# A change to a kernel

A Trainium2 kernel in raw Bass. Each change is traced through the code before it is run; then its result is given, and at the end why.

## The inputs

From the reference program:

~~~python
kernel_name = 'mk_recurrent_d2_jaxref_r4_c12e85'
~~~

The reference program's inputs, by name, type and shape:

~~~text
L0_attn_x: float32 [8, 512, 256]
L0_attn_Wq: float32 [256, 256]
L0_attn_Wk: float32 [256, 256]
L0_attn_Wv: float32 [256, 256]
L0_attn_norm_w: float32 [8, 32]
L0_attn_Wo: float32 [256, 256]
L0_attn_bo: float32 [256]
L0_attn_diff_weight: float32 []
L0_ffn_w_route: float32 [8, 256]
L0_ffn_compress: float32 [16, 256]
L0_ffn_routed: float32 [8, 256, 16]
L1_attn_W_in: float32 [3072, 256]
L1_attn_b_in: float32 [3072]
L1_attn_k_dist_emb: float32 [11, 64]
L1_attn_v_dist_emb: float32 [11, 64]
L1_attn_W_out: float32 [256, 1024]
L1_attn_b_out: float32 [256]
L1_ffn_theta: float32 [256, 256]
L1_ffn_phi: float32 [256, 256]
L1_ffn_theta_noise: float32 [256, 256]
L1_ffn_phi_noise: float32 [256, 256]
~~~

## The kernel

This version passes the check below. Parts that the changes do not touch are left out, as marked.

~~~python
from contextlib import ExitStack
import numpy as np
import concourse.bass as bass
from concourse import mybir
F32 = mybir.dt.float32
F32R = mybir.dt.float32r
I32 = mybir.dt.int32
ALU = mybir.AluOpType
ACT = mybir.ActivationFunctionType
X = mybir.AxisListType.X
P = 128
B, S, E = 8, 512, 256
KC = E // P
QT = S // P
# ... lines 15 to 18 left out
HG = 4
HALF = 4
UNITS = 16
NE, R = 8, 16
WCAT = E + NE + R
# ... lines 24 to 26 left out
PAIRS = 2
SUMS = PAIRS * HALF
# ... lines 29 to 32 left out
LAG = 2
SCALE0 = float(F0) ** -0.5
EPS32 = float(np.finfo(np.float32).eps)
H1 = 16
D1 = 64
HP = H1 // 2
NREL = 8
NS = 64
NT1 = S // NS
TOK = NS * B
TT = TOK // P
BLK = 32
# ... lines 45 to 51 left out
def stand_alone(eng, passed):
    eng.sem_inc(passed, 1)
def over_batches(eng, body, before=1, after=1):
# ... lines 55 to 77 left out
def layer0_jobs(b):
# ... lines 79 to 81 left out
    for slot, (kind, shift, k) in zip(SLOTS, JOBS):
# ... lines 83 to 85 left out
        jobs.append((slot, kind, HALF * b + shift if by_half else b + shift, k))
# ... lines 87 to 94 stand in the diff
ROOM = 16384
class Shared:
    def __init__(self, nc, ctx):
        def sb(name, shape, dt=F32):
            return ctx.enter_context(nc.sbuf_tensor(name, shape, dt))
        def rooms(*shapes):
            parts, at = [], 0
            for shape in shapes:
                size = int(np.prod(shape))
                part = room[:, at:at + size]
                names = "abc"[:len(shape)]
                if len(shape) > 1:
                    part = part.rearrange(f"p ({' '.join(names)}) -> p {' '.join(names)}",
                                          **{n: d for n, d in zip(names[:-1], shape[:-1])})
                parts.append(part)
# ... lines 110 to 119 stand in the diff
        self.kdb = self.ot[:, 6, 0:HP * 2 * NREL].rearrange("p (h c) -> p h c", h=HP)
# ... lines 121 to 168 stand in the diff
            return ctx.enter_context(nc.sbuf_tensor(name, shape, dt))
        def bank(name):
            return ctx.enter_context(nc.psum_tensor(name, [P, 512], F32))
        def sem(name):
            return ctx.enter_context(nc.semaphore(name))
# ... lines 174 to 183 left out
        pick = sb("pick", [P, HALF, BLK])
        mhalf = sb("mhalf", [P, QT])
        xb, xn = shared.xb, shared.xn
        stat, mv = sb("stat", [P, QT, 6]), sb("mv", [P, QT, 2])
        veps, rstd = sb("veps", [P, QT]), sb("rstd", [P, QT])
        negm, nmr = sb("negm", [P, QT]), sb("nmr", [P, QT])
# ... lines 190 to 197 stand in the diff
        mh, ml = sb("mh", [HG * QT, P], F32R), sb("ml", [HG * QT, P], F32R)
        probs = shared.probs
        sums = shared.sums
        wqk = sums[:, 0, 0:2, :].rearrange("p a (k n) -> p a k n", k=HALF)
        at = shared.at
# ... lines 203 to 206 left out
        ot = sb("ot", [P, KC, S])
# ... lines 208 to 210 left out
        th, sg = sb("th", [P, QT, E]), sb("sg", [P, 2, QT, E])
        s_, g_ = sg[:, 0, :, :], sg[:, 1, :, :]
        an = sg[:, :, :, :].rearrange("p a b (s h e) -> p (a b s) h e", s=2, h=HG).rearrange(
            "p (t s) h e -> p t s h e", t=QT)
        xr, x1o = sb("xr", [P, QT, E]), sb("x1o", [P, 2, E])
# ... lines 216 to 218 left out
        d_bank = bank("d_bank")
        misc = bank("misc0")
        first_banks = (a_bank, d_bank, misc, t_bank[0], t_bank[1])
        last_banks = (misc, s_bank[0], s_bank[1], s_bank[2], t_bank[0], t_bank[1])
# ... lines 223 to 225 left out
        m.w_load = sem("w_load0")
        m.wsplit = sem("wsplit0")
        m.x_load = sem("x_load0")
# ... lines 229 to 235 left out
        m.xt_psum = sem("xt_psum0")
        m.xt_high = sem("xt_high0")
        m.xt_low = sem("xt_low0")
# ... lines 239 to 254 left out
        m.exp_done = sem("exp_done0")
        m.a_done = sem("a_done0")
        m.d_done = sem("d_done0")
        m.a_evac = sem("a_evac0")
        m.d_evac = sem("d_evac0")
        m.td_psum = sem("td_psum0")
        m.recip_ok = sem("recip_ok0")
        m.ta_psum = sem("ta_psum0")
        m.an_ok = sem("an_ok0")
        m.o_ok = sem("o_ok0")
        m.ss_ok = sem("ss_ok0")
        m.ms_ok = sem("ms_ok0")
        m.rms_ok = sem("rms_ok0")
        m.ot_psum = sem("ot_psum0")
        m.ot_evac = sem("ot_evac0")
        m.prod_ok = sem("prod_ok0")
        m.ones = sem("ones0")
# ... lines 272 to 279 left out
        m.zt_evac = sem("zt_evac0")
# ... lines 281 to 283 left out
        m.wf_gate = sem("wf_gate0")
# ... lines 285 to 302 stand in the diff
# ... lines 303 to 305 left out
        def _(sp):
# ... lines 307 to 338 left out
            def load_x(b):
                wait(sp, m.xn_ok, QT * b)
                stand_alone(sp, m.sp_passed)
                sp.dma_start(xb[:, :, :], io["x"][b].rearrange("(t p) c -> p t c", p=P)).then_inc(m.x_load, 16)
            def load_residual(b):
                wait(sp, m.x1_ok, QT * b)
                stand_alone(sp, m.sp_passed)
                sp.dma_start(xr[:, :, :], io["x"][b].rearrange("(t p) c -> p t c", p=P)).then_inc(m.xr_load, 16)
# ... lines 347 to 353 stand in the diff
                park_parts(i)
                if i == 2:
# ... lines 356 to 365 stand in the diff
                            if not (isinstance(b, int) and b >= B - 2):
# ... lines 367 to 388 left out
# ... lines 389 to 402 stand in the diff
            def job(kind, i, k, bank):
# ... lines 404 to 432 left out
                if kind == "TA":
                    pe.wait_ge(m.a_evac, HALF * (i + 1))
                    for hf in range(HALF):
# ... lines 436 to 442 stand in the diff
                if kind == "ZT":
# ... lines 444 to 470 left out
            def value_step(b, hf, c):
                y = HALF * b + hf
                hg = hf // 2
                if c == 0:
                    wait(pe, m.a_evac, y)
                if hf == 0:
                    pe.wait_ge(m.v_ok, QT * b + c + 1)
                pe.wait_ge(m.exp_done, UNITS * y + 4 * c + 4)
                for h in range(HG):
                    mm = pe.matmul(a_bank[BLK * h:BLK * h + BLK, :],
# ... lines 481 to 488 stand in the diff
                for h in range(HG):
                    mm = pe.matmul(d_bank[BLK * h:BLK * h + BLK, :], pick[:, hf, :], sums[:, pair, h, :],
                                   start=first, stop=last)
                mm.then_inc(m.d_done, 1)
            prev = None
            def side(kind, i, k):
                nonlocal prev
                wait(pe, *drained(*prev))
                job(kind, i, k, misc)
                prev = (kind, i, 0 if kind in ("PROJ", "M") else k)
# ... lines 499 to 519 left out
            def body(b):
# ... lines 521 to 526 left out
                for hf in range(HALF):
                    for w in range(UNITS):
# ... lines 529 to 533 left out
                        if w % 4 == 3:
                            step = 4 * hf + w // 4 - LAG
                            if step >= 0:
# ... lines 537 to 542 stand in the diff
                                denominators(b, hf - 1, pair)
                            elif not (isinstance(b, int) and b < 1):
                                denominators(b - 1, HALF - 1, pair)
                        for (jh, jw), kind, i, k in jobs:
# ... lines 547 to 562 stand in the diff
                job(kind, i, k, last_banks[n % len(last_banks)])
        @block.scalar
        def _(act):
# ... lines 566 to 575 left out
            def side(kind, i, k, bank=misc):
# ... lines 577 to 592 left out
                if kind == "M":
                    act.wait_ge(m.m_psum, i + 1)
                    wait(act, m.m_placed, 16 * MROWS * i)
                    act.activation(mh[:, :], bank[0:HG * QT, 0:P], ACT.Copy).then_inc(m.m_high, 1)
                if kind == "DEV":
                    act.wait_ge(m.d_done, SUMS * (i + 1))
# ... lines 599 to 605 stand in the diff
                    act.activation(th[:, k, :], o[:, k, :], ACT.Square, accum_out=ss[:, k:k + 1]).then_inc(m.ss_ok, 1)
                if kind == "OT":
                    act.wait_ge(m.ot_psum, KC * i + k + 1)
# ... lines 609 to 627 left out
            def values_out(y, hf):
                act.wait_ge(m.a_done, 4 * (y + 1))
                if hf % 2:
# ... lines 631 to 636 stand in the diff
            act.wait_ge(m.fold, 5)
            def body(b):
                first = isinstance(b, int) and b < 1
                jobs = layer0_jobs(b)
                for hf in range(HALF):
                    for w in range(UNITS):
# ... lines 643 to 654 left out
                        for (jh, jw), kind, i, k in jobs:
                            if (jh, jw) == (hf, w):
                                side(kind, i, k)
# ... lines 658 to 673 stand in the diff
                    dve.bn_stats(stat[:, t, :], xb[:, t, :]).then_inc(m.stats, 1)
# ... lines 675 to 789 left out
            def body(b):
# ... lines 791 to 793 left out
                for hf in range(HALF):
                    for w in range(UNITS):
# ... lines 796 to 798 left out
                        if not (isinstance(b, int) and b >= B - 2):
                            for n in range(2):
                                if (hf, w) == STATS[n]:
# ... lines 802 to 818 stand in the diff
# ... lines 819 to 828 left out
            def add_pair(b, hf, pair):
                pool.wait_ge(m.exp_done, UNITS * (HALF * b + hf) + 8 * (pair + 1))
                wait(pool, m.d_done, SUMS * b + PAIRS * hf + pair - 1)
                for h in range(HG):
                    add = pool.tensor_tensor(sums[:, pair, h, :], probs[:, 2 * pair, h, :], probs[:, 2 * pair + 1, h, :],
                                             ALU.add)
                add.then_inc(m.sum_ok, 1)
            def add_maps(b):
                pool.wait_ge(m.an_ok, QT * (b + 1))
                wait(pool, m.ot_psum, KC * b)
                wait(pool, m.ss_ok, QT * b)
# ... lines 840 to 845 stand in the diff
                pool.tensor_tensor(z[:, :, :, :], gt[:, 6, :, :].unsqueeze(3).to_broadcast([P, QT, NE, R]),
                                   lc[:, :, NE:NE + R].unsqueeze(2).to_broadcast([P, QT, NE, R]),
                                   ALU.mult).then_inc(m.z_ok, 1)
# ... lines 849 to 876 left out
            def body(b):
# ... lines 878 to 894 left out
                add_pair(b, 2, 1)
# ... lines 896 to 910 stand in the diff
def layer1_steps():
    steps = [("V", k) for k in range(2 * TT)] + [("Q", 0), ("K", 0)]
    for hp in range(HP):
# ... lines 914 to 923 left out
def layer1(nc, io, shared, x1_dram, out):
    with ExitStack() as ctx:
        def sb(name, shape, dt=F32):
            return ctx.enter_context(nc.sbuf_tensor(name, shape, dt))
        def banks(name, n=1):
# ... lines 929 to 948 stand in the diff
        xt_h, xt_l = sb("xt_h1", [P, KC, TOK], F32R), sb("xt_l1", [P, KC, TOK], F32R)
        qt, kt = sb("qt", [P, 2, TOK]), shared.kt
# ... lines 951 to 954 left out
        ot = shared.ot
# ... lines 956 to 959 left out
# ... lines 960 to 988 stand in the diff
        m.rstd_ok = sem("rstd_ok1")
        m.xn_ok = sem("xn_ok1")
        m.xt_psum = sem("xt_psum1")
        m.xt_high = sem("xt_high1")
        m.xt_low = sem("xt_low1")
# ... lines 994 to 998 left out
        m.v_psum = sem("v_psum1")
        m.v_ok = sem("v_ok1")
# ... lines 1001 to 1036 left out
        m.pe_passed = sem("pe_passed1")
        m.stored = (m.stored_even, m.stored_odd)
# ... lines 1039 to 1042 left out
                    "PD": (m.pdt_ok, i + 1)}[kind]
# ... lines 1044 to 1050 stand in the diff
            def rows(i):
                return x1_dram.rearrange("n s c -> (n s) c").rearrange("(i t p) c -> i p t c", t=TT, p=P)[i]
            def load_x(i):
# ... lines 1054 to 1069 stand in the diff
                    stand_alone(sp, m.sp_passed)
                    sp.dma_start(o_rows[i, W_ORDER[t]], so[:, t % 2, :]).then_inc(m.stored[t % 2], 16)
# ... lines 1072 to 1075 left out
        def _(pe):
# ... lines 1077 to 1087 left out
            def transposes(i, kc, bank=misc):
                pe.wait_ge(m.xn_ok, i + 1)
                if bank is misc:
                    misc_free()
                for t in range(TT):
                    mm = pe.transpose(bank[:, t * P:(t + 1) * P], xn[:, t, kc * P:(kc + 1) * P], ident[:, :])
                mm.then_inc(m.xt_psum, 1)
                if bank is misc:
                    prev_misc[0] = ("XT", i, kc)
            def free_pr(i, kind, k):
                n = through_pr.index((kind, k))
                if n >= 2:
                    wait(pe, *drained(through_pr[n - 2][0], i, through_pr[n - 2][1]))
# ... lines 1101 to 1120 stand in the diff
                last = isinstance(i, int) and i >= NT1 - 1
# ... lines 1122 to 1129 left out
                mm.then_inc(m.r_psum, 1)
                prev_misc[0] = ("R", i, 0)
# ... lines 1132 to 1142 stand in the diff
# ... lines 1143 to 1207 left out
                              start=False, stop=True).then_inc(m.w_psum, 1)
# ... lines 1209 to 1224 stand in the diff
                    wait(act, m.qk_psum, 2 * HP * i)
# ... lines 1226 to 1228 left out
                act.activation(xt[:, kc, :], bank[:, :], ACT.Copy)
# ... lines 1230 to 1239 stand in the diff
                act.activation(ex[:, k % 2, :, :, :], sc[:, k % 2, :, :, :], ACT.Exp, scale=D1 ** -0.5).then_inc(m.ex_ok, 1)
            def body(i):
# ... lines 1242 to 1248 stand in the diff
                        if k == 0:
                            wait(act, m.o_psum, HP * i)
                        c = 512 * (k % 2)
                        act.activation(v[:, k // 2, c:c + 512], pr[:, through_pr.index(("V", k)) % 2, :],
# ... lines 1253 to 1258 stand in the diff
                        bank = pr[:, through_pr.index((kind, k)) % 2, :]
                        act.activation((qt, kt)[side][:, k % 2, :], bank, ACT.Identity,
                                       bias=bqkv[:, HP * side + k:HP * side + k + 1]).then_inc(m.qk_ok, 1)
# ... lines 1262 to 1285 left out
                act.activation(pdt[:, :], misc[:, :], ACT.Copy).then_inc(m.pdt_ok, 1)
            over_batches(act, body)
# ... lines 1288 to 1294 stand in the diff
                    dve.bn_stats(stat[:, t, :], xb[:, t, :]).then_inc(m.stats, 1)
                dve.wait_ge(m.stats, TT * (i + 1))
                wait(dve, m.veps_ok, i)
                stand_alone(dve, m.dve_passed)
                for t in range(TT):
                    dve.bn_aggr(mv[:, t, :], stat[:, t, :]).then_inc(m.aggr, 1)
# ... lines 1301 to 1394 left out
            def gate_output(i, n):
                t = W_ORDER[n]
                dve.wait_ge(m.so_ok, TT * i + n + 1)
                dve.scalar_tensor_tensor(so[:, n % 2, :], so[:, n % 2, :], 0.5, q2[:, t, :], op0=ALU.mult,
                                         op1=ALU.mult).then_inc(m.sg_ok, 1)
                dve.wait_ge(m.sg_ok, TT * i + n + 1)
# ... lines 1401 to 1424 stand in the diff
                last = isinstance(i, int) and i >= NT1 - 1
# ... lines 1426 to 1460 left out
        def _(pool):
# ... lines 1462 to 1468 stand in the diff
# ... lines 1469 to 1478 left out
            def weigh(i, k):
                pool.wait_ge(m.rc_ok, HP * i + k + 1)
                pool.tensor_tensor(ex[:, k % 2, :, :, :], ex[:, k % 2, :, :, :],
# ... lines 1482 to 1488 stand in the diff
# ... lines 1489 to 1516 left out
    kdx = np.zeros((2, D1, 2, NREL), np.float32)
    vdx = np.zeros((2, D1, HP, H1, NREL), np.float32)
    for h in range(2):
        kdx[h, :, h, :] = kd.T
        for hp in range(HP):
# ... lines 1522 to 1542 left out
    pick = np.zeros((P, HALF, BLK), np.float32)
# ... lines 1544 to 1562 left out
        shared = Shared(nc, ctx)
# ... lines 1564 to 1570 left out
    arrays, io = {}, []
# ... lines 1572 to 1580 left out
~~~

## The check

Each version is built for the chip and then run in the instruction-level simulator with its race detector on. The run must end, and the outputs must be finite and agree with the reference within bounds. A version can fail by a data race, a semaphore race, a deadlock, NaN or inf, wrong values, a read of memory that it has not written, or a refusal by the build. The simulator fills memory that was never written with NaN and refuses most reads of bytes that still belong to an earlier tile. The race detector takes semaphore waits and drains, with what follows from them, as order. Queue order serves between TensorE's matmuls and transposes, except in the row-tile case below; on another engine it does not order a compute instruction's write after an earlier compute instruction's read, whatever the distance. It also counts as data races, when nothing orders them, two engines on one PSUM bank and 32-partition quadrant, reads included; two matmuls from different row tiles of one tiling mode into one bank and quadrant; and two Pool instructions in which different Q7 cores both read or both write the same 16 partitions, the cores being counted from each operand's start partition. A wait on an engine's compute instruction covers its earlier compute instructions. Most reads of SBUF or PSUM bytes last written under another tensor's name are refused, padding included.

## Change 1, to the kernel above

~~~diff
--- before.py
+++ after.py
@@ -87,8 +87,11 @@
     return jobs
 FIRST_JOBS = [("XT", 0, 0), ("XT", 0, 1), ("PROJ", 0, 0), ("PROJ", 1, 0), ("V", 0, 0), ("V", 0, 1),
               ("PROJ", 2, 0), ("M", 0, 0)]
-LAST_JOBS = [("TD", B - 1, 0)] + [("TA", B - 1, t) for t in range(QT)] + [("OT", B - 1, 0), ("OT", B - 1, 1),
-             ("ZT", B - 1, 0)] + [("WF", B - 1, t) for t in range(QT)]
+LAST_JOBS = [("ZT", B - 1, 0), ("TA", B - 1, 0), ("TA", B - 1, 1), ("TD", B - 1, 0), ("TA", B - 1, 2), ("TA", B - 1, 3),
+             ("OT", B - 1, 0), ("OT", B - 1, 1)] + [("WF", B - 1, t) for t in range(QT)]
+TRIG = tuple((1, w) for w in (0, 1, 2, 3, 4, 8, 9, 10)) + tuple((2, w) for w in (0, 1, 2, 3, 8, 9, 10))
+WIN_PIECES = 8
+WIN_BATCHES = (1, B - 2)
 TWO_PI = (6.28125, 0.0019350051879882812, 3.019916050561733e-07)
 ROUND = 1.5 * 2.0 ** 23
 PI_BELOW = 3.1415925
@@ -110,10 +113,15 @@
                 at += size
             assert at == ROOM
             return parts
+        room_at = -(-nc.sbuf_base // 32) * 32
         room = sb("room", [P, ROOM])
+        sb("stacks", [P, 2 * HALF * HG // 2 * S])
+        assert nc.sbuf_base == room_at + 4 * (ROOM + 2 * HALF * HG // 2 * S)
+        def at(name, shape, dt, offset):
+            return nc.alloc_sbuf_tensor_at(name, shape, dt, offset=offset)[(slice(None),) * len(shape)]
         self.probs, self.sums, self.at, self.xb, self.xn = rooms(
             (4, HG, S), (2, HG, S), (HALF, S), (QT, E), (QT, E))
-        self.work, self.ot, self.q2, self.th, self.wout, self.sq, self.kt = rooms(
+        self.low, self.ot, self.q2, self.th, self.wout, self.sq, self.kt = rooms(
             (KC * 3 * H1 * D1,), (HP, TOK), (TT, E), (TT, E), (HP, E), (2, 2 * E), (2, TOK))
         self.wqn = self.ot[:, 0:4, :].rearrange("p a b -> p (a b)").rearrange("p (h c) -> p h c", h=HP)
         self.vdx = self.ot[:, 4:6, :].rearrange("p a b -> p (a b)").rearrange("p (h c) -> p h c", h=HP)
@@ -121,48 +129,86 @@
         self.ones = self.ot[:, 7, 0:P]
         halves = [part[:, i, :].rearrange("p (k n) -> p k n", k=KC) for part in (self.sq, self.kt) for i in range(2)]
         self.ang, self.turns = halves[0::2], halves[1::2]
-        self.noise = (self.q2[:, 0:KC, :], self.th[:, 0:KC, :])
         self.ident = sb("ident", [P, P])
         self.bqkv = sb("bqkv", [P, 3 * HP])
         self.apart = sb("apart", [P, BLK])
         self.own = sb("own", [P, NREL])
         self.kdx = sb("kdx", [P, 2, NREL])
+        self.win = sb("win", [P, KC, 3 * H1 * D1])
+        self.work = self.win[:, :, :].rearrange("p k n -> p (k n)")
+        wide = KC * 3 * H1 * D1
+        stacks_at = room_at + 4 * ROOM
+        slot = 4 * HG // 2 * S
+        self.qst = [at(f"qst{i}", [P, HG // 2, S], F32R, stacks_at + 2 * i * slot) for i in range(HALF)]
+        self.kst = [at(f"kst{i}", [P, HG // 2, S], F32R, stacks_at + (2 * i + 1) * slot) for i in range(HALF)]
+        assert 4 * wide == 2 * (HALF - 1) * slot
+        self.win_l = at("win_l", [P, KC, 3 * H1 * D1], F32R, room_at)
+        self.win_h = at("win_h", [P, KC, 3 * H1 * D1], F32R, stacks_at)
+        self.cs_h = at("cs_h", [P, KC, 2 * E], F32R, stacks_at + 4 * wide)
+        self.xb1 = at("xb1", [P, TT, E], F32, stacks_at + 4 * (wide + 2 * KC * E))
+        self.gk = sb("gk", [P, KC, H1, NREL])
+        self.halfpi = sb("halfpi", [P, 1])
+        self.consts = ctx.enter_context(nc.semaphore("consts1"))
+        self.w_high = ctx.enter_context(nc.semaphore("w_high1"))
+        self.w_low = ctx.enter_context(nc.semaphore("w_low1"))
+        self.g_psum = ctx.enter_context(nc.semaphore("g_psum1"))
+        self.g_ok = ctx.enter_context(nc.semaphore("g_ok1"))
+        self.sin_ok = ctx.enter_context(nc.semaphore("sin_ok1"))
+        self.cs_high = ctx.enter_context(nc.semaphore("cs_high1"))
+        self.x_load = ctx.enter_context(nc.semaphore("x_load1"))
+        self.x1_stored_even = ctx.enter_context(nc.semaphore("x1_stored_even"))
+        self.x1_stored_odd = ctx.enter_context(nc.semaphore("x1_stored_odd"))
+        self.x1_stored_first = ctx.enter_context(nc.semaphore("x1_stored_first"))
+        self.k_load = ctx.enter_context(nc.semaphore("k_load1"))
         self.w_load = ctx.enter_context(nc.semaphore("w_load1"))
         self.b_load = ctx.enter_context(nc.semaphore("b_load1"))
         self.theta_load = ctx.enter_context(nc.semaphore("theta_load1"))
         self.trig = ctx.enter_context(nc.semaphore("trig1"))
-    B_LOADS, THETA_LOADS = 8, 4
+    B_LOADS, K_LOADS, THETA_LOADS = 3, 4, 4
+    def load_weights(self, sp, io, n):
+        cols = slice(n * 3 * H1 * D1 // WIN_PIECES, (n + 1) * 3 * H1 * D1 // WIN_PIECES)
+        sp.dma_start(self.win[:, :, cols],
+                     io["win"].rearrange("(k p) n -> p k n", p=P)[:, :, cols]).then_inc(self.w_load, 16)
+    def load_angles(self, sp, io):
+        for dst, name in ((self.ang[0], "theta"), (self.turns[0], "theta_noise"), (self.ang[1], "phi"),
+                          (self.turns[1], "phi_noise")):
+            sp.dma_start(dst, io[name].rearrange("(k p) n -> p k n", p=P)).then_inc(self.theta_load, 16)
+        for dst, src in ((self.kdx[:, :, :], io["kdx"]), (self.bqkv[:, :], io["bqkv"]),
+                         (self.apart[:, :], io["apart"]), (self.own[:, :], io["own"])):
+            sp.dma_start(dst, src).then_inc(self.k_load, 16)
     def load_first(self, sp, io):
-        for dst, name in ((self.ang[0], "theta"), (self.noise[0], "theta_noise"), (self.ang[1], "phi"),
-                          (self.noise[1], "phi_noise")):
-            sp.dma_start(dst, io[name].rearrange("(k p) n -> p k n", p=P)).then_inc(self.theta_load, 16)
-        sp.dma_start(self.work.rearrange("p (k n) -> p k n", k=KC),
-                     io["win"].rearrange("(k p) n -> p k n", p=P)).then_inc(self.w_load, 16)
-        for dst, src in (
-                (self.wqn, io["wqn"].rearrange("(h p) c -> p h c", p=P)), (self.vdx, io["vdx"]),
-                (self.kdx[:, :, :], io["kdx"]), (self.bqkv[:, :], io["bqkv"]), (self.apart[:, :], io["apart"]),
-                (self.own[:, :], io["own"]), (self.ones, io["ones"])):
-            sp.dma_start(dst, src).then_inc(self.b_load, 16)
+        sp.dma_start(self.wqn, io["wqn"].rearrange("(h p) c -> p h c", p=P)).then_inc(self.b_load, 16)
     def load_last(self, sp, io):
-        sp.dma_start(self.wout, io["wout"].rearrange("(h p) c -> p h c", p=P)).then_inc(self.b_load, 16)
-    def less_turns(self, dve, a):
+        for dst, src in ((self.ones, io["ones"]), (self.vdx, io["vdx"]),
+                         (self.wout, io["wout"].rearrange("(h p) c -> p h c", p=P))):
+            sp.dma_start(dst, src).then_inc(self.k_load, 16)
+    def load_tokens(self, sp, x1_dram):
+        sp.dma_start(self.xb1, x1_dram.rearrange("n s c -> (n s) c").rearrange("(i t p) c -> i p t c", t=TT, p=P)[0]
+                     ).then_inc(self.x_load, 16)
+    def less_turns(self, dve, step):
+        a, op = step // 8, step % 8
         ang, turns = self.ang[a], self.turns[a]
-        if a == 0:
+        if step == 0:
             dve.wait_ge(self.theta_load, 16 * self.THETA_LOADS)
-        n = 8 * a
-        dve.tensor_tensor(ang, ang, self.noise[a], ALU.add).then_inc(self.trig, 1)
-        dve.wait_ge(self.trig, n + 1)
-        dve.tensor_scalar(turns, ang, float(1 / (2 * np.pi)), ROUND, ALU.mult, ALU.add).then_inc(self.trig, 1)
-        dve.wait_ge(self.trig, n + 2)
-        dve.tensor_scalar(turns, turns, ROUND, None, ALU.subtract).then_inc(self.trig, 1)
-        dve.wait_ge(self.trig, n + 3)
-        for i, c in enumerate(TWO_PI):
-            dve.scalar_tensor_tensor(ang, turns, -c, ang, op0=ALU.mult, op1=ALU.add).then_inc(self.trig, 1)
-            dve.wait_ge(self.trig, n + 4 + i)
-        dve.tensor_scalar(ang, ang, PI_BELOW, -PI_BELOW, ALU.min, ALU.max).then_inc(self.trig, 1)
-        if a == 0:
-            dve.wait_ge(self.trig, n + 7)
+        elif op:
+            dve.wait_ge(self.trig, step)
+        if op == 0:
+            dve.tensor_tensor(ang, ang, turns, ALU.add).then_inc(self.trig, 1)
+        if op == 1:
+            dve.tensor_scalar(turns, ang, float(1 / (2 * np.pi)), ROUND, ALU.mult, ALU.add).then_inc(self.trig, 1)
+        if op == 2:
+            dve.tensor_scalar(turns, turns, ROUND, None, ALU.subtract).then_inc(self.trig, 1)
+        if 3 <= op < 6:
+            dve.scalar_tensor_tensor(ang, turns, -TWO_PI[op - 3], ang, op0=ALU.mult, op1=ALU.add).then_inc(self.trig, 1)
+        if op == 6:
+            dve.tensor_scalar(ang, ang, PI_BELOW, -PI_BELOW, ALU.min, ALU.max).then_inc(self.trig, 1)
+        if op == 7:
             dve.scalar_tensor_tensor(turns, ang, -1.0, ang, op0=ALU.mult, op1=ALU.max).then_inc(self.trig, 1)
+    def low_weights(self, dve, n, part):
+        dve.wait_ge(self.w_high, n + 1)
+        cols = slice(part * H1 * D1, (part + 1) * H1 * D1)
+        dve.tensor_tensor(self.win_l[:, :, cols], self.win[:, :, cols],
+                          self.win_h[:, :, cols].bitcast(F32), ALU.subtract).then_inc(self.w_low, 1)
 def layer0(nc, io, io1, shared, x1_dram):
     with ExitStack() as ctx:
         def sb(name, shape, dt=F32):
@@ -190,8 +236,7 @@
         xt = sb("xt", [P, KC, S])
         xt_h, xt_l = sb("xt_h", [P, KC, S], F32R), sb("xt_l", [P, KC, S], F32R)
         qk_h, qk_l = sb("qk_h", [P, S], F32R), sb("qk_l", [P, S], F32R)
-        qst = [sb(f"qst{i}", [P, HG // 2, S], F32R) for i in range(HALF)]
-        kst = [sb(f"kst{i}", [P, HG // 2, S], F32R) for i in range(HALF)]
+        qst, kst = shared.qst, shared.kst
         v = sb("v", [P, QT, E])
         lc = sb("lc", [P, QT, NE + R])
         negmax = sb("negmax", [P, 2, HG, QT])
@@ -285,18 +330,18 @@
         m.sg_ok = sem("sg_ok0")
         m.xr_load = sem("xr_load0")
         m.x1_ok = sem("x1_ok0")
-        m.x1_stored_even = sem("x1_stored_even0")
-        m.x1_stored_odd = sem("x1_stored_odd0")
+        m.x1_stored_even, m.x1_stored_odd = shared.x1_stored_even, shared.x1_stored_odd
         m.sp_passed = sem("sp_passed0")
         m.dve_passed = sem("dve_passed0")
         m.pool_passed = sem("pool_passed0")
+        m.pe_passed = sem("pe_passed0")
         m.x1_stored = (m.x1_stored_even, m.x1_stored_odd)
         def x1_tile(b, t):
-            return o[:, t, :] if isinstance(b, int) and b >= B - 1 else x1o[:, t % 2, :]
+            return shared.q2[:, t, :] if isinstance(b, int) and b >= B - 1 else x1o[:, t % 2, :]
         def drained(kind, i, k):
             return {"XT": (m.xt_low, KC * i + k + 1), "PROJ": (m.qk_low, i + 1), "V": (m.lc_ok, QT * i + k + 1),
                     "M": (m.m_low, i + 1), "TD": (m.recip_ok, i + 1), "TA": (m.an_ok, QT * i + k + 1),
-                    "OT": (m.ot_evac, KC * i + k + 1), "ZT": (m.zt_evac, i + 1),
+                    "GK": (shared.g_ok, 1), "OT": (m.ot_evac, KC * i + k + 1), "ZT": (m.zt_evac, i + 1),
                     "WF": (m.wf_gate, QT * i + k + 1)}[kind]
         LOADS = 10
         GATES = 17
@@ -347,7 +392,8 @@
             def store_x1(b, t):
                 sp.wait_ge(m.x1_ok, QT * b + t + 1)
                 stand_alone(sp, m.sp_passed)
-                sp.dma_start(x1_dram[t * P:(t + 1) * P, b, :], x1_tile(b, t)).then_inc(m.x1_stored[t % 2], 16)
+                stored = shared.x1_stored_first if isinstance(b, int) and (b, t) == (B - 1, 0) else m.x1_stored[t % 2]
+                sp.dma_start(x1_dram[t * P:(t + 1) * P, b, :], x1_tile(b, t)).then_inc(stored, 16)
             sp.wait_ge(m.ones, HALF)
             load_x(1)
             for i in range(3):
@@ -356,10 +402,15 @@
                     place_max(0, 0)
                 fill_stacks(i, i)
             def body(b):
+                if isinstance(b, int) and b >= B - 1:
+                    sp.wait_ge(m.xt_psum, KC * B)
+                    shared.load_angles(sp, io1)
                 for hf, v_, kind, i, k in slots(b):
                     if kind == "PROJ":
                         park_parts(i)
                         fill_stacks(i, k)
+                        if isinstance(b, int) and b in WIN_BATCHES:
+                            shared.load_weights(sp, io1, HALF * WIN_BATCHES.index(b) + hf)
                     if kind == "M":
                         place_max(i, k)
                         if hf == 0:
@@ -389,14 +440,16 @@
             load_residual(B - 1)
             sp.wait_ge(m.a_done, 16 * B)
             sp.wait_ge(m.d_done, SUMS * B)
-            sp.wait_ge(m.xt_psum, KC * B)
             shared.load_first(sp, io1)
             sp.wait_ge(m.ta_psum, QT * B)
             shared.load_last(sp, io1)
-            for t in range(QT):
+            for t in range(2):
                 store_x1(B - 1, t)
-            for stored in m.x1_stored:
-                sp.wait_ge(stored, 16 * B * QT // 2)
+            sp.wait_ge(shared.x1_stored_even, 16 * (QT // 2) * (B - 1))
+            sp.wait_ge(shared.x1_stored_first, 16)
+            shared.load_tokens(sp, x1_dram)
+            for t in range(2, QT):
+                store_x1(B - 1, t)
         @block.tensor
         def _(pe):
             pe.wait_ge(m.w_load, 16 * LOADS)
@@ -436,7 +489,7 @@
                         mm = pe.transpose(bank[:, hf * P:(hf + 1) * P], at[:, hf, k * P:(k + 1) * P], ident[:, :])
                     mm.then_inc(m.ta_psum, 1)
                 if kind == "OT":
-                    pe.wait_ge(m.o_ok, i + 1)
+                    pe.wait_ge(m.o_ok, B - 1 + QT if isinstance(i, int) and i >= B - 1 else i + 1)
                     for t in range(QT):
                         mm = pe.transpose(bank[:, t * P:(t + 1) * P], o[:, t, k * P:(k + 1) * P], ident[:, :])
                     mm.then_inc(m.ot_psum, 1)
@@ -481,8 +534,18 @@
                                    v[:, c, hg * P + h * DH0:hg * P + (h + 1) * DH0], probs[:, c, h, :],
                                    start=(c == 0), stop=(c == 3))
                 mm.then_inc(m.a_done, 1)
+            def last_denominators(c):
+                pe.wait_ge(m.exp_done, HALF * UNITS * B - UNITS + 4 * c + 4)
+                for h in range(HG):
+                    mm = pe.matmul(d_bank[BLK * h:BLK * h + BLK, :], pick[:, HALF - 1, :], probs[:, c, h, :],
+                                   start=False, stop=(c == 3))
+                if c % 2:
+                    mm.then_inc(m.d_done, 1)
+                else:
+                    stand_alone(pe, m.pe_passed)
             def denominators(b, hf, pair):
-                first, last = (hf, pair) == (0, 0), (hf, pair) == (HALF - 1, PAIRS - 1)
+                first = (hf, pair) == (0, 0)
+                last = (hf, pair) == (HALF - 1, PAIRS - 1) and not (isinstance(b, int) and b >= B - 1)
                 if first:
                     wait(pe, m.d_evac, b)
                 pe.wait_ge(m.sum_ok, SUMS * b + PAIRS * hf + pair + 1)
@@ -537,6 +600,10 @@
                                 value_step(b, step // 4, step % 4)
                             elif not (isinstance(b, int) and b < 1):
                                 value_step(b - 1, (step + 16) // 4, (step + 16) % 4)
+                            if last and hf == HALF - 1 and w >= 7:
+                                last_denominators(w // 4 - 1)
+                            if last and (hf, w) == (HALF - 1, UNITS - 1):
+                                value_step(b, hf, 2)
                         if w in SUM_STEPS:
                             pair = SUM_STEPS.index(w)
                             if hf:
@@ -547,16 +614,25 @@
                             if (jh, jw) == (hf, w):
                                 side(kind, i, (3, 0, 1, 2)[hf] if kind == "PROJ" else k)
             over_batches(pe, body, 2, 2)
-            for step in range(16 - LAG, 16):
-                value_step(B - 1, step // 4, step % 4)
-            for pair in range(PAIRS):
-                denominators(B - 1, HALF - 1, pair)
+            last_denominators(3)
+            value_step(B - 1, HALF - 1, 3)
             wait(pe, *drained(*prev))
             pe.wait_ge(m.max_done, B * HALF * UNITS)
             pe.wait_ge(m.exp_done, B * HALF * UNITS)
             for n, (kind, i, k) in enumerate(LAST_JOBS):
                 if n >= len(last_banks):
                     pe.wait_ge(*drained(*LAST_JOBS[n - len(last_banks)]))
+                if (kind, k) == ("OT", 0):
+                    pe.wait_ge(m.td_psum, B)
+                    pe.wait_ge(m.d_evac, B)
+                    pe.wait_ge(shared.b_load, 16)
+                    pe.wait_ge(shared.k_load, 16 * shared.K_LOADS)
+                    for hp in range(HP):
+                        for kc in range(KC):
+                            mm = pe.matmul(d_bank[:, kc * P + 2 * NREL * hp:kc * P + 2 * NREL * (hp + 1)],
+                                           shared.wqn[:, hp, kc * P:(kc + 1) * P],
+                                           shared.kdx[:, :, :].rearrange("p a b -> p (a b)"), start=True, stop=True)
+                    mm.then_inc(shared.g_psum, 1)
                 if kind == "WF" and k == 0:
                     pe.wait_ge(m.ot_evac, KC * B)
                     pe.wait_ge(m.zt_evac, B)
@@ -599,7 +675,7 @@
                     wait(act, m.td_psum, i)
                     act.activation(dt_[:, :], d_bank[:, :], ACT.Copy).then_inc(m.d_evac, 1)
                 if kind == "SQ":
-                    act.wait_ge(m.o_ok, i + 1)
+                    act.wait_ge(m.o_ok, i + 1 + (k if isinstance(i, int) and i >= B - 1 else 0))
                     if k == 0:
                         wait(act, m.ms_ok, i)
                         wait(act, m.wf_gate, QT * i)
@@ -631,6 +707,9 @@
                     act.activation(at[:, hf, :], a_bank[:, :], ACT.Copy, scale=neg_dw[:, 0:1]).then_inc(m.a_evac, 1)
                 else:
                     act.activation(at[:, hf, :], a_bank[:, :], ACT.Copy).then_inc(m.a_evac, 1)
+            def high_weights(part):
+                cols = slice(part * H1 * D1, (part + 1) * H1 * D1)
+                act.activation(shared.win_h[:, :, cols], shared.win[:, :, cols], ACT.Copy).then_inc(shared.w_high, 1)
             normalise(0, range(QT))
             for n, (kind, i, k) in enumerate(FIRST_JOBS):
                 side(kind, i, k, first_banks[n % len(first_banks)])
@@ -658,16 +737,25 @@
                         if not first and (hf, w) in SQUARES:
                             side("SQ", b - 1, SQUARES.index((hf, w)))
             over_batches(act, body, 2, 2)
+            act.wait_ge(shared.w_load, 16 * WIN_PIECES)
+            high_weights(2)
+            side("DEV", B - 1, 0)
             values_out(HALF * B - 1, HALF - 1)
-            side("DEV", B - 1, 0)
+            high_weights(0)
             for n, (kind, i, k) in enumerate(LAST_JOBS):
                 side(kind, i, k, last_banks[n % len(last_banks)])
+                if (kind, k) == ("ZT", 0):
+                    high_weights(1)
                 if (kind, k) == ("TA", QT - 1):
                     for t in range(QT):
                         side("SQ", i, t)
+                    act.wait_ge(shared.g_psum, 1)
+                    act.activation(shared.gk[:, :, :, :].rearrange("p k h r -> p (k h r)"), d_bank[:, 0:KC * P],
+                                   ACT.Copy).then_inc(shared.g_ok, 1)
         @block.vector
         def _(dve):
             dve.memset(mhalf[:, :], -0.5).then_inc(m.mhalf_ok, 1)
+            dve.memset(shared.halfpi[:, :], float(np.pi / 2)).then_inc(shared.consts, 1)
             def norm_stats(b, tiles):
                 dve.wait_ge(m.x_load, 16 * (b + 1))
                 for t in tiles:
@@ -802,17 +890,23 @@
                                     norm_stats(b + 2, (2 * n, 2 * n + 1))
                             if (hf, w) == NORM_ENDS:
                                 norm_ends(b + 2)
+                        if last and (hf, w) in TRIG:
+                            shared.less_turns(dve, TRIG.index((hf, w)))
                         if (hf, w) in GATE:
                             gate(b, GATE.index((hf, w)))
                         for (jh, jw), kind, i, k in jobs:
                             if (jh, jw) == (hf, w):
                                 side(kind, i, k)
             over_batches(dve, body, 2, 2)
-            for n, (kind, i, k) in enumerate(LAST_JOBS):
-                if (kind, k) == ("WF", 0):
-                    shared.less_turns(dve, 0)
-                side(kind, i, k, last_banks[n % len(last_banks)])
-            shared.less_turns(dve, 1)
+            dve.wait_ge(m.a_done, 16 * B)
+            dve.wait_ge(m.d_done, SUMS * B)
+            shared.low_weights(dve, 0, 2)
+            for kind, i, k in [("TD", B - 1, 0)] + [("TA", B - 1, t) for t in range(QT)]:
+                side(kind, i, k, last_banks[LAST_JOBS.index((kind, i, k)) % len(last_banks)])
+            for n, part in ((1, 0), (2, 1)):
+                shared.low_weights(dve, n, part)
+            for k in range(QT):
+                side("WF", B - 1, k, last_banks[LAST_JOBS.index(("WF", B - 1, k)) % len(last_banks)])
         @block.gpsimd
         def _(pool):
             def rstd_of(b):
@@ -840,6 +934,14 @@
                 maps = an[:, :, :, :, :].rearrange("p t (g i) h e -> p t g i (h e)", g=2)
                 pool.tensor_tensor(o[:, :, :].rearrange("p t (g n) -> p t g n", g=2), maps[:, :, :, 0, :],
                                    maps[:, :, :, 1, :], ALU.add).then_inc(m.o_ok, 1)
+            def add_last_maps(k):
+                pool.wait_ge(m.an_ok, QT * (B - 1) + k + 1)
+                if k == 0:
+                    pool.wait_ge(m.ot_psum, KC * (B - 1))
+                    pool.wait_ge(m.ss_ok, QT * (B - 1))
+                maps = an[:, k, :, :, :].rearrange("p (g i) h e -> p g i (h e)", g=2)
+                pool.tensor_tensor(o[:, k, :].rearrange("p (g n) -> p g n", g=2), maps[:, :, 0, :],
+                                   maps[:, :, 1, :], ALU.add).then_inc(m.o_ok, 1)
             def gated(b):
                 pool.wait_ge(m.gate, GATES * (b + 1))
                 wait(pool, m.zt_psum, b)
@@ -896,15 +998,16 @@
                 if not first:
                     residual(b - 1, 1)
                 gated(b)
-                add_pair(b, 3, 0)
+                if not last:
+                    add_pair(b, 3, 0)
                 if not (isinstance(b, int) and b >= B - 2):
                     rstd_of(b + 2)
                 if not first:
                     residual(b - 1, 2)
                     residual(b - 1, 3)
             over_batches(pool, body, 2, 2)
-            add_pair(B - 1, 3, 1)
-            add_maps(B - 1)
+            for k in range(QT):
+                add_last_maps(k)
             rms_of(B - 1)
             for k in range(QT):
                 residual(B - 1, k)
@@ -929,20 +1032,19 @@
             return ctx.enter_context(nc.psum_tensor(name, [P, n, 512], F32))
         def sem(name):
             return ctx.enter_context(nc.semaphore(name))
-        W3 = 3 * H1 * D1
-        win_h, win_l = sb("win_h", [P, KC, W3], F32R), sb("win_l", [P, KC, W3], F32R)
-        cs_h, cs_l = sb("cs_h", [P, KC, 2 * E], F32R), sb("cs_l", [P, KC, 2 * E], F32R)
+        win_h, win_l = shared.win_h, shared.win_l
+        cs_h, cs_l = shared.cs_h, sb("cs_l", [P, KC, 2 * E], F32R)
         wout = shared.wout
-        gk = sb("gk", [P, KC, H1, NREL])
+        gk = shared.gk
         ud = sb("ud", [P, E])
         beta = sb("beta", [P, H1, NREL])
         bqkv, bout = shared.bqkv, sb("bout", [P, E])
         ident, apart, own, kdx = shared.ident, shared.apart, shared.own, shared.kdx
-        mhalf, halfpi = sb("mhalf1", [P, TT]), sb("halfpi", [P, 1])
+        mhalf = sb("mhalf1", [P, TT])
         work = shared.work
         v = work[:, 0:TT * H1 * D1].rearrange("p (t n) -> p t n", t=TT)
         rm = work[:, TT * H1 * D1:].rearrange("p (h t k) -> p h t k", t=TT, h=H1)
-        xb, xn, xr = sb("xb1", [P, TT, E]), sb("xn1", [P, TT, E]), sb("xr1", [P, TT, E])
+        xb, xn, xr = shared.xb1, sb("xn1", [P, TT, E]), sb("xr1", [P, TT, E])
         stat, mv = sb("stat1", [P, TT, 6]), sb("mv1", [P, TT, 2])
         veps, rstd = sb("veps1", [P, TT]), sb("rstd1", [P, TT])
         xt = sb("xt1", [P, KC, TOK])
@@ -960,29 +1062,22 @@
         sq, q2, th = shared.sq, shared.q2, shared.th
         so = sb("so", [P, 2, E])
         wqn, vdx, kdb, ones = shared.wqn, shared.vdx, shared.kdb, shared.ones
-        ang, turns, noise = shared.ang, shared.turns, shared.noise
-        w_in = work.rearrange("p (k n) -> p k n", k=KC)
-        cs = xr[:, :, :].rearrange("p (k a) n -> p k (a n)", k=KC)
+        cs = (shared.turns[0], shared.ang[1])
         pr = banks("pr", 2)
         s_ps = banks("s_ps", 2)
         o_ps = banks("o_ps", 2)
         misc = banks("misc1")[:, 0, :]
         fin = banks("fin")[:, 0, :]
         m = Semaphores()
-        m.w_high = sem("w_high1")
-        m.w_low = sem("w_low1")
-        m.w_load, m.b_load, m.theta_load = shared.w_load, shared.b_load, shared.theta_load
+        m.w_high, m.w_low, m.k_load = shared.w_high, shared.w_low, shared.k_load
         m.bout_load = sem("bout_load1")
-        m.trig = shared.trig
-        m.sin_ok = sem("sin_ok1")
-        m.cs_high = sem("cs_high1")
+        m.sin_ok, m.cs_high = shared.sin_ok, shared.cs_high
         m.cs_low = sem("cs_low1")
         m.zero_pt = sem("zero_pt1")
         m.consts_ok = sem("consts_ok1")
         m.kdb_ok = sem("kdb_ok1")
-        m.g_psum = sem("g_psum1")
-        m.g_ok = sem("g_ok1")
-        m.x_load = sem("x_load1")
+        m.g_psum, m.g_ok = shared.g_psum, shared.g_ok
+        m.x_load = shared.x_load
         m.stats = sem("stats1")
         m.aggr = sem("aggr1")
         m.veps_ok = sem("veps_ok1")
@@ -1044,7 +1139,7 @@
         steps = layer1_steps()
         through_pr = [x for x in steps if x[0] in "VQKF"] + [("W", 1), ("W", 2)]
         assert len(through_pr) % 2 == 0
-        BLOADS, TLOADS = shared.B_LOADS, shared.THETA_LOADS
+        KLOADS = shared.K_LOADS + shared.B_LOADS
         block = ctx.enter_context(nc.Block())
         @block.sync
         def _(sp):
@@ -1054,16 +1149,16 @@
                 wait(sp, m.xn_ok, i)
                 stand_alone(sp, m.sp_passed)
                 sp.dma_start(xb[:, :, :], rows(i)).then_inc(m.x_load, 16)
-            load_x(0)
             sp.dma_start(bout[:, :], io["bout"].partition_broadcast(P)).then_inc(m.bout_load, 16)
             def body(i):
-                if isinstance(i, int) and i == 0:
-                    sp.wait_ge(m.cs_low, 1)
                 wait(sp, m.x2_ok, TT * i)
                 stand_alone(sp, m.sp_passed)
                 sp.dma_start(xr[:, :, :], rows(i)).then_inc(m.xr_load, 16)
                 if not (isinstance(i, int) and i >= NT1 - 1):
                     load_x(i + 1)
+                if isinstance(i, int) and i == 0:
+                    sp.wait_ge(shared.x1_stored_even, 16 * (B * QT // 2 - 1))
+                    sp.wait_ge(shared.x1_stored_odd, 16 * (B * QT // 2))
                 o_rows = out.rearrange("n s c -> (n s) c").rearrange("(i t p) c -> i t p c", t=TT, p=P)
                 for t in range(TT):
                     sp.wait_ge(m.x2_ok, TT * i + t + 1)
@@ -1101,20 +1196,14 @@
                 elif not (isinstance(i, int) and i < 1):
                     wait(pe, *drained(through_pr[n - 2][0], i - 1, through_pr[n - 2][1]))
                 return pr[:, n % 2, :]
-            pe.wait_ge(m.b_load, 16 * BLOADS)
-            for hp in range(HP):
-                for kc in range(KC):
-                    pe.matmul(o_ps[:, 0, kc * P + 2 * NREL * hp:kc * P + 2 * NREL * (hp + 1)],
-                              wqn[:, hp, kc * P:(kc + 1) * P], kdx[:, :, :].rearrange("p a b -> p (a b)"),
-                              start=True, stop=True)
-            for kc in range(KC):
-                transposes(0, kc, (misc, fin)[kc])
+            pe.wait_ge(m.k_load, 16 * KLOADS)
             pe.wait_ge(m.kdb_ok, HP)
             for hp in range(HP):
                 mm = pe.matmul(o_ps[:, 1, 2 * NREL * hp:2 * NREL * (hp + 1)], ones, kdb[:, hp, :],
                                start=True, stop=True)
             mm.then_inc(m.g_psum, 1)
-            pe.wait_ge(m.g_ok, 2)
+            for kc in range(KC):
+                transposes(0, kc, (misc, fin)[kc])
             pe.wait_ge(m.w_low, 1)
             pe.wait_ge(m.zero_pt, 2)
             def body(i):
@@ -1132,11 +1221,12 @@
                 for kind, k in steps:
                     if isinstance(i, int) and i == 0 and (kind, k) == ("Q", 0):
                         pe.wait_ge(m.w_low, 3)
+                        pe.wait_ge(m.xt_low, KC)
                         for hp in range(HP):
                             mm = pe.matmul(fin[:, 0:E], vdx[:, hp, :], wout[:, hp, :], start=(hp == 0), stop=(hp == HP - 1))
                         mm.then_inc(m.g_psum, 1)
                     if isinstance(i, int) and i == 0 and (kind, k) == ("F", 0):
-                        pe.wait_ge(m.cs_low, 1)
+                        pe.wait_ge(m.cs_low, 2)
                     if kind == "V":
                         t, half = k // 2, k % 2
                         c = 2 * H1 * D1 + 512 * half
@@ -1209,16 +1299,13 @@
             over_batches(pe, body)
         @block.scalar
         def _(act):
-            act.wait_ge(m.w_load, 16)
-            for part in (2, 0, 1):
-                cols = slice(part * H1 * D1, (part + 1) * H1 * D1)
-                act.activation(win_h[:, :, cols], w_in[:, :, cols], ACT.Copy).then_inc(m.w_high, 1)
-            act.wait_ge(m.trig, 15)
-            act.wait_ge(m.consts_ok, 2)
-            act.activation(cs[:, :, 0:E], turns[0], ACT.Sin, scale=-1.0, bias=halfpi[:, 0:1]).then_inc(m.sin_ok, 1)
-            act.activation(cs[:, :, E:2 * E], ang[1], ACT.Sin).then_inc(m.sin_ok, 1)
+            act.wait_ge(shared.trig, 15)
+            act.wait_ge(shared.consts, 1)
+            act.activation(cs[0], cs[0], ACT.Sin, scale=-1.0, bias=shared.halfpi[:, 0:1]).then_inc(m.sin_ok, 1)
+            act.activation(cs[1], cs[1], ACT.Sin).then_inc(m.sin_ok, 1)
             act.wait_ge(m.sin_ok, 2)
-            act.activation(cs_h[:, :, :], cs, ACT.Copy).then_inc(m.cs_high, 1)
+            for a in range(2):
+                act.activation(cs_h[:, :, E * a:E * (a + 1)], cs[a], ACT.Copy).then_inc(m.cs_high, 1)
             def transposed(i, kc, bank=misc):
                 act.wait_ge(m.xt_psum, KC * i + kc + 1)
                 if kc == 0:
@@ -1230,10 +1317,8 @@
                 act.activation(xt_h[:, kc, :], bank[:, :], ACT.Copy).then_inc(m.xt_high, 1)
             for kc in range(KC):
                 transposed(0, kc, (misc, fin)[kc])
-            act.wait_ge(m.g_psum, 1)
-            act.activation(gk[:, :, :, :].rearrange("p k h r -> p (k h r)"), o_ps[:, 0, 0:KC * P], ACT.Copy).then_inc(m.g_ok, 1)
+            act.wait_ge(m.g_psum, 2)
             act.activation(beta[:, :, :].rearrange("p h r -> p (h r)"), o_ps[:, 1, 0:P], ACT.Copy).then_inc(m.g_ok, 1)
-            act.wait_ge(m.w_low, 3)
             def exp_pair(i, k):
                 act.wait_ge(m.sub_ok, HP * i + k + 1)
                 wait(act, m.pt_ok, 4 * (HP * i + k - 1))
@@ -1242,7 +1327,7 @@
                 last = isinstance(i, int) and i >= NT1 - 1
                 for kind, k in steps:
                     if isinstance(i, int) and i == 0 and (kind, k) == ("Q", 0):
-                        act.wait_ge(m.g_psum, 2)
+                        act.wait_ge(m.g_psum, 3)
                         act.activation(ud[:, :], fin[:, 0:E], ACT.Copy).then_inc(m.g_ok, 1)
                     if kind == "V":
                         act.wait_ge(m.v_psum, 2 * TT * i + k + 1)
@@ -1253,6 +1338,8 @@
                                        ACT.Copy).then_inc(m.v_ok, 1)
                     if kind in ("Q", "K"):
                         side = int(kind == "K")
+                        if isinstance(i, int) and (i, kind, k) == (0, "K", 0):
+                            act.wait_ge(m.cs_low, 2)
                         n = 2 * HP * i + 2 * k + side
                         act.wait_ge(m.qk_psum, n + 1)
                         wait(act, m.s_psum, HP * i + k - 1)
@@ -1288,7 +1375,6 @@
         @block.vector
         def _(dve):
             dve.memset(mhalf[:, :], -0.5).then_inc(m.consts_ok, 1)
-            dve.memset(halfpi[:, :], float(np.pi / 2)).then_inc(m.consts_ok, 1)
             def norm_stats(i):
                 dve.wait_ge(m.x_load, 16 * (i + 1))
                 for t in range(TT):
@@ -1401,24 +1487,19 @@
                 if n == 0:
                     dve.wait_ge(m.xr_load, 16 * (i + 1))
                 dve.tensor_tensor(so[:, n % 2, :], so[:, n % 2, :], xr[:, t, :], ALU.add).then_inc(m.x2_ok, 1)
-            def low_weights(n, part):
-                dve.wait_ge(m.w_high, n + 1)
-                cols = slice(part * H1 * D1, (part + 1) * H1 * D1)
-                dve.tensor_tensor(win_l[:, :, cols], w_in[:, :, cols], win_h[:, :, cols].bitcast(F32),
-                                  ALU.subtract).then_inc(m.w_low, 1)
-            dve.wait_ge(m.b_load, 16 * BLOADS)
+            norm_stats(0)
+            dve.wait_ge(m.k_load, 16 * KLOADS)
             for hp in range(HP):
                 dve.tensor_scalar(kdb[:, hp, :], kdx[:, :, :].rearrange("p a b -> p (a b)"), bqkv[:, hp:hp + 1], None,
                                   ALU.mult).then_inc(m.kdb_ok, 1)
-            low_weights(0, 2)
-            norm_stats(0)
-            low_weights(1, 0)
             normalise(0)
             for kc in range(KC):
                 low_parts(0, kc, (misc, fin)[kc])
-            low_weights(2, 1)
-            dve.wait_ge(m.cs_high, 1)
-            dve.tensor_tensor(cs_l[:, :, :], cs, cs_h[:, :, :].bitcast(F32), ALU.subtract).then_inc(m.cs_low, 1)
+            dve.wait_ge(m.cs_high, 2)
+            for a in range(2):
+                cols = slice(E * a, E * (a + 1))
+                dve.tensor_tensor(cs_l[:, :, cols], cs[a], cs_h[:, :, cols].bitcast(F32),
+                                  ALU.subtract).then_inc(m.cs_low, 1)
             dve.wait_ge(m.g_ok, 2)
             dve.wait_ge(m.bout_load, 16)
             def body(i):
@@ -1462,7 +1543,7 @@
             for i in range(2):
                 pool.memset(pt[i][:, :, :, :], 0.0).then_inc(m.zero_pt, 1)
                 pool.wait_ge(m.zero_pt, i + 1)
-            pool.wait_ge(m.consts_ok, 2)
+            pool.wait_ge(m.consts_ok, 1)
             pool.wait_ge(m.x_load, 16)
             def rstd_of(i):
                 pool.wait_ge(m.aggr, TT * (i + 1))
@@ -1482,7 +1563,7 @@
                                    rc[:, k % 2, :, :].unsqueeze(3).to_broadcast([P, 2, TT, BLK]),
                                    ALU.mult).then_inc(m.p_ok, 1)
             rstd_of(0)
-            pool.wait_ge(m.b_load, 16 * BLOADS)
+            pool.wait_ge(m.k_load, 16 * KLOADS)
             pool.wait_ge(m.w_low, 3)
             def body(i):
                 last = isinstance(i, int) and i >= NT1 - 1
~~~

### Trace

1. Hunks in order.
   - LAST_JOBS is reordered (ZT, TA0, TA1, TD, TA2, TA3, OT, WF). TRIG, WIN_PIECES and WIN_BATCHES are new.
   - Shared: `win` gets its own buffer. `win_l` overlays the room; `win_h`, `cs_h`, `xb1`, `qst` and `kst` overlay `stacks`. Semaphores become shared. `k_load` takes four loads in `load_angles` and three in `load_last`; `b_load` takes `wqn`. `less_turns` is cut into steps.
   - Layer 0: the last x1 tiles go to `shared.q2`, and `x1_stored_first` is used. SP loads weights and angles early, and token 0 before the last stores.
   - PE: `last_denominators` replaces the last two pool sums, and GK matmuls go into `d_bank`.
   - ACT gets `high_weights` and the GK copy. DVE gets `low_weights` and a new tail order. Pool gets `add_last_maps`.
   - Layer 1: the matching set-up is removed, waits go to `k_load` at 16*7, `cs` is split in two, and SP waits for the x1 stores in body 0.

2. Space in the room, in floats.
   - Layer 0 has probs 0..8191, sums 8192..12287, at 12288..14335, xb 14336..15359 and xn 15360..16383.
   - Layer 1 has low 0..6143, ot 6144..10239, q2 10240..11263, th to 12287, wout to 14335, sq to 15359 and kt to 16383. Both total 16384.
   - Stacks: 8192 floats. `win_h` takes 6144 (qst/kst 0 to 2), `cs_h` 1024 and `xb1` 1024, which fits exactly.

3. Does `win_l` overwrite live probs? DVE first does `dve.wait_ge(m.a_done, 16 * B)` and `dve.wait_ge(m.d_done, SUMS * B)`. In the last batch d_done gets six increments from hf 0..2 and two from `if c % 2` (c = 1, 3), so 8, and 64 overall. The value steps and the new denominator matmuls are all covered. Closed.

4. Does `win_h` overwrite stacks still being read? ACT runs `high_weights(2)` after its own last exponentials, and each of those needed the PE scores. The scores are the readers of `qst` and `kst`, so those reads are finished. `xb1`, in kst[3], is loaded after the same a_done and d_done waits. Closed.

5. Do the last denominators accumulate properly or deadlock?
   - They run at hf 3 with w = 7, 11, 15, giving c = 0, 1, 2; c = 3 runs after the loop. Each has start=False, so the bits set by (0,0) stay.
   - At c = 0 the wait is 512 - 16 + 4 = 500, the fourth exponential of unit group 31, whose scores PE has already issued.
   - At w = 15, c = 2 waits for 508, exponential w = 11. Its slot was freed by value step 10 at w = 3.
   - No wait points to later PE work. Value step (3,2) at w = 15 and (3,3) after the loop are each run once.

6. Last banks: ZT misc, TA0 s0, TA1 s1, TD s2, TA2 t0, TA3 t1, then OT0 misc, OT1 s0, WF0 to WF3 on s1, s2, t0, t1. DVE's `LAST_JOBS.index(...) % len(last_banks)` gives the same banks. PE waits `drained` of the job six back each time. DVE runs TD before TA0, and PE reaches TD without waiting on a drained TA. No cycle.

7. OT waits for o_ok at B - 1 + QT = 11. Seven batches give 7 and `add_last_maps` gives 4. SQ k waits 8 + k. Both agree.

8. GK writes `d_bank` after `pe.wait_ge(m.d_evac, B)`, so ACT has left the bank. It fills columns 0..255, and ACT reads `d_bank[:, 0:KC * P]` after g_psum 1. The bank use is in order.

9. The operands of GK are `wqn` under b_load 16 (one load only) and `kdx` under `pe.wait_ge(shared.k_load, 16 * shared.K_LOADS)`, that is 64. Which increments can reach 64?
   - `load_angles` issues four DMAs on `k_load` (kdx, bqkv, apart, own). `load_last` issues three more on the same semaphore (ones, vdx, wout).
   - SP issues `load_last` after `sp.wait_ge(m.ta_psum, QT * B)`. PE gives that count with TA3, job 5, before its k_load wait at job 6. So the three later DMAs may be in flight while PE waits.

10. Is anything ordering the four early loads before the three later ones? SP's waits between them, as printed, include a_done, d_done and ta_psum, besides those of its usual slots. Of the loads, DVE's `less_turns` waits on theta_load only. No printed line before PE's waits on k_load. The Trainium skill's page on DMA says completion is not FIFO per issuing engine, and that two DMAs in flight sharing one semaphore can let a wait pass with the earlier one not landed. For example kdx at 8, bqkv, apart and own at 16 each, and ones at 8 also make 64. So a different set of increments meets the wait. The suspicion stands: a semaphore race, with kdx as the bytes at risk.

11. The author's x1 stores are kept clear of this: even waits for 16*14 before (B-1, 2) is issued, and (B-1, 0) has its own semaphore. The later totals, 16*15 and 16*16, are full counts. The layer 1 waits on k_load at 112 = 7 loads are full too. Only the 64 is partial.

12. Do stores from `shared.q2` collide with layer 1? Tiles 1 to 3 are still being read by DMA when layer 0 ends without a wait. SP waits for them in body 0, after issuing load_x(1). `q2` is read by `gate_output` before x2_ok, so it is written earlier, by lines left out. No printed line orders that write after the stores. This is a possible data race; its deciding lines and the effect of the block's end are not printed.

13. DRAM: token group 0 and 1 use rows 0..127, which are tile 0, covered by x1_stored_first. Group 2 is loaded in body 1, after the full wait. Closed.

14. Weights: pieces 4*0 + hf and 4*1 + hf make 8, each 384 columns, and ACT waits 16*8. This rests on SP's batches 1 and 6 being peeled, a line left out.

15. Weighing: the k_load wait of 64 in layer 0 is met first and holds on every schedule as an ambiguity. The q2 question comes later, in layer 1, and partly rests on unseen lines. The forecast is a failure by a semaphore race on `k_load`, with a data race over `q2` as the next candidate.

Verdict before the run: it fails with a semaphore race (chance of passing: 14 in 100).

### Result

The version passed the check. It also gave the right result on a Trainium2 chip.

## Why change 1 passed

A near version failed with a data race:

~~~text
RaceCondition: Single-core race (core 0)
WRITE(win) without proper synchronization with prior op READ(win) which is DVE instruction #955, but this WRITE is only synchronized with DVE instructions through #954.
Prior Instruction I-9911 : DVE TensorTensor wait:S[w_high1]>=3 out=[dt.float32r@win_l_51_set+1024:[[6144, 128], [3072, 2], [1, 1024]]] in=[dt.float32@win_set+1024:[[6144, 128], [3072, 2], [1, 1024]], dt.float32@win_h_52_set+1024:[[6144, 128], [3072, 2], [1, 1024]]] op=AluOpType.subtract  update:S[w_low1]++1
[cut]
~~~

From that version to this one (the hunks that bear on the fault; 6 others are left out):

~~~diff
--- before.py
+++ after.py
@@ -734,18 +738,13 @@
                             side("SQ", b - 1, SQUARES.index((hf, w)))
             over_batches(act, body, 2, 2)
+            act.wait_ge(shared.w_load, 16 * WIN_PIECES)
+            high_weights(2)
             side("DEV", B - 1, 0)
             values_out(HALF * B - 1, HALF - 1)
-            act.wait_ge(shared.trig, 15)
-            act.wait_ge(shared.consts, 1)
-            act.activation(shared.turns[0], shared.turns[0], ACT.Sin, scale=-1.0,
-                           bias=shared.halfpi[:, 0:1]).then_inc(shared.sin_ok, 1)
-            act.activation(shared.ang[1], shared.ang[1], ACT.Sin).then_inc(shared.sin_ok, 1)
-            act.wait_ge(shared.w_load, 16 * WIN_PIECES)
+            high_weights(0)
             for n, (kind, i, k) in enumerate(LAST_JOBS):
                 side(kind, i, k, last_banks[n % len(last_banks)])
                 if (kind, k) == ("ZT", 0):
-                    for part in (2, 0):
-                        cols = slice(part * H1 * D1, (part + 1) * H1 * D1)
-                        act.activation(shared.win_h[:, :, cols], shared.win[:, :, cols], ACT.Copy).then_inc(shared.w_high, 1)
+                    high_weights(1)
                 if (kind, k) == ("TA", QT - 1):
                     for t in range(QT):
@@ -754,9 +753,4 @@
                     act.activation(shared.gk[:, :, :, :].rearrange("p k h r -> p (k h r)"), d_bank[:, 0:KC * P],
                                    ACT.Copy).then_inc(shared.g_ok, 1)
-            act.activation(shared.win_h[:, :, H1 * D1:2 * H1 * D1], shared.win[:, :, H1 * D1:2 * H1 * D1],
-                           ACT.Copy).then_inc(shared.w_high, 1)
-            act.wait_ge(shared.sin_ok, 2)
-            for a, src in enumerate((shared.turns[0], shared.ang[1])):
-                act.activation(shared.cs_h[:, :, E * a:E * (a + 1)], src, ACT.Copy).then_inc(shared.cs_high, 1)
         @block.vector
         def _(dve):
@@ -905,7 +899,10 @@
                                 side(kind, i, k)
             over_batches(dve, body, 2, 2)
+            dve.wait_ge(m.a_done, 16 * B)
+            dve.wait_ge(m.d_done, SUMS * B)
+            shared.low_weights(dve, 0, 2)
             for kind, i, k in [("TD", B - 1, 0)] + [("TA", B - 1, t) for t in range(QT)]:
                 side(kind, i, k, last_banks[LAST_JOBS.index((kind, i, k)) % len(last_banks)])
-            for n, part in enumerate((2, 0)):
+            for n, part in ((1, 0), (2, 1)):
                 shared.low_weights(dve, n, part)
             for k in range(QT):
@@ -1494,8 +1501,4 @@
                 dve.tensor_tensor(cs_l[:, :, cols], cs[a], cs_h[:, :, cols].bitcast(F32),
                                   ALU.subtract).then_inc(m.cs_low, 1)
-            normalise(0)
-            for kc in range(KC):
-                low_parts(0, kc, (misc, fin)[kc])
-            shared.low_weights(dve, 2, 1)
             dve.wait_ge(m.g_ok, 2)
             dve.wait_ge(m.bout_load, 16)
~~~

The easiest place to break is `win`. Layer 1 reuses it as `work`, so `v` occupies its first 4096 floats, while `low_weights` still reads `self.win`. The change also deletes ACT's `act.wait_ge(m.w_low, 3)`, which in the old kernel stood before ACT's V copies into `v`.

In this version all three `low_weights` calls run in layer 0: part 2 at once, then `for n, part in ((1, 0), (2, 1))`. ACT feeds them there with `high_weights(1)` after ZT. DVE's `kdb` writes come later on the same engine. PE waits `m.kdb_ok` for HP before any V matmul, and ACT copies V only after `m.v_psum`. By the check's rule that a wait on an engine's compute instruction covers its earlier compute instructions, ACT's write follows the read.

The near version kept `shared.low_weights(dve, 2, 1)` in layer 1, after `low_parts`. Its message names that instruction: wait `w_high1` >= 3, columns from 1024, DVE #955, with the write synchronized only through #954. PE waits just `w_low` 1 before V. The writer is cut off; likely it is ACT's V copy, since the read's first run, floats 1024 to 2047, lies inside `v`. Its second run, 4096 to 5119, lies in `rm`, whose writer is not printed.

The trace in hindsight. Step 10 went wrong. It said no printed line ordered the four early `k_load` DMAs, and skipped the line directly above PE's k_load wait: `pe.wait_ge(shared.b_load, 16)`. That waits for `wqn`, issued by SP after them. The Trainium skill's DMA page says a semaphore increment lands only after every earlier write from that SDMA engine, across queues. `wqn` has 128 partitions on both sides, so by that page's rule it uses all 16 engines. At 16, then, all four early loads and their increments have landed, and `k_load` holds at least 64 whatever `load_last` does. The partial-count hazard quoted in step 10 therefore does not apply, and step 15, which said that the ambiguity holds on every schedule, was wrong with it. Which rule the detector used is not shown.

No step visited the deleted `act.wait_ge(m.w_low, 3)` against the reuse of `win` as `work`, the place where the near version failed.

Step 12's `q2` question was left open. The passing run reported no such race; the printed lines alone do not close it.

To carry over. When a last reader of a buffer moves, or a wait on it is deleted, trace every later writer under the buffer's other views back to that read. Before calling a shared DMA semaphore's partial count ambiguous, check whether a wait on a later 16-engine DMA issued by the same engine already covers the earlier ones.
